# A change to a kernel

A Trainium2 kernel in Tile for eight cores. Each change is traced through the code before it is run; then its result is given, and at the end why.

## The inputs

From the reference program:

~~~python
kernel_name = 'mk_hybrid_d1_jaxref_r8_5f1b7d'
~~~

The reference program's inputs, by name, type and shape, before any split over the cores:

~~~text
L0_attn_a_x: bfloat16 [8, 512, 128]
L0_attn_a_w_qkv: bfloat16 [128, 384]
L0_attn_a_b_qkv: bfloat16 [384]
L0_attn_a_w_out: bfloat16 [128, 128]
L0_attn_a_b_out: bfloat16 [128]
L0_attn_a_ln_g: bfloat16 [128]
L0_attn_a_ln_b: bfloat16 [128]
L0_attn_b_Wq: bfloat16 [128, 128]
L0_attn_b_Wk: bfloat16 [128, 128]
L0_attn_b_Wv: bfloat16 [128, 128]
L0_attn_b_Wo: bfloat16 [128, 128]
L0_ffn_Wr: bfloat16 [8, 128]
L0_ffn_br: bfloat16 [8]
L0_ffn_W1: bfloat16 [8, 512, 128]
L0_ffn_b1: bfloat16 [8, 512]
L0_ffn_W2: bfloat16 [8, 128, 512]
L0_ffn_b2: bfloat16 [8, 128]
L0_ffn_ln_w: bfloat16 [128]
L0_ffn_ln_b: bfloat16 [128]
~~~

## The kernel

This version passes the check below.

~~~python
import numpy as np
import ml_dtypes
import concourse.bass as bass
import concourse.tile as tile
from concourse import mybir
F = mybir.dt.float32
B = mybir.dt.bfloat16
R = mybir.dt.float32r
ACT = mybir.ActivationFunctionType
ALU = mybir.AluOpType
AX = mybir.AxisListType
def input_shard_spec():
    return {"L0_attn_a_x": (("core_a", "core_b", "hbm"), None, None)}
def _consts():
    ident = np.eye(128, dtype=np.float32)
    cent = ident - 1.0 / 128.0
    blk = np.full((128, 128), -1e30, np.float32)
    for h in range(16):
        blk[8 * h:8 * h + 8, 8 * h:8 * h + 8] = 0.0
    caus = np.where(np.arange(128)[:, None] > np.arange(128)[None, :], -1e30, 0.0).astype(np.float32)
    fold = ident.copy()
    fold[:, 127] = -1.0
    fold[127, :] = 0.0
    return np.concatenate([ident, cent, fold.T, caus, blk, -ident[:, 0:8]], axis=1).astype(ml_dtypes.bfloat16)
def kernel(tc, ins, outs):
    nc = tc.nc
    V, A, G, T, S = nc.vector, nc.scalar, nc.gpsimd, nc.tensor, nc.sync
    I = {k[3:]: v for k, v in ins.items()}
    cb_d = nc.inline_tensor(_consts(), name="cb_np")
    with tc.sbuf_pool(name="per", bufs=1) as P, tc.sbuf_pool(name="wk", bufs=2) as W, \
            tc.psum_pool(name="big", bufs=2) as PB, tc.psum_pool(name="ac", bufs=1) as PA, tc.psum_pool(name="sm", bufs=1) as PS, \
            tc.psum_pool(name="half", bufs=2) as PY:
        def per(name, shape, dt):
            return P.tile(shape, dt, name=name)
        def view(t, shape):
            n = int(np.prod(shape[1:]))
            v = t[0:shape[0], 0:n]
            if len(shape) == 3:
                v = v.rearrange("p (a b) -> p a b", b=shape[2])
            return v
        def sm(shape, dt=F):
            return view(PS.tile([128, 512 if dt == F else 1024], dt, name="sm", tag="sm"), shape)
        def acc(shape):
            return view(PA.tile([128, 512], F, name="acc", tag="acc"), shape)
        def big(shape):
            return view(PB.tile([128, 1024], F, name="big", tag="big"), shape)
        def half(shape):
            return view(PY.tile([128, 512], F, name="half", tag="half"), shape)
        x = per("x", [128, 4, 128], B)
        cb = per("cb", [128, 648], B)
        wqkv = per("wqkv", [128, 384], B)
        gb = per("gb", [128, 2], B)
        brow = per("brow", [1, 512], B)
        wout = per("wout", [128, 128], B)
        w1n = per("w1n", [128, 32, 128], B)
        w1t = per("w1t", [128, 32, 128], B)
        w2t = per("w2t", [128, 4, 8, 128], B)
        wrn = per("wrn", [8, 128], B)
        brr = per("brr", [128, 8], B)
        b2p = per("b2p", [128, 128], B)
        lnwb = per("lnwb", [128, 2, 128], B)
        bw = per("bw", [128, 4, 128], B)
        row = lambda ap: ap.rearrange("(a d) -> a d", a=1)
        col = lambda ap: ap.rearrange("(p a) -> p a", a=1)
        zb = per("zb", [128, 512], B)
        G.memset(zb[:], 0.0)
        G.memset(brr[:], 0.0)
        G.memset(b2p[:], 0.0)
        S.dma_start(out=cb[:, 0:256], in_=cb_d[:, 0:256])
        A.dma_start(out=gb[:, 0:1], in_=col(I["attn_a_ln_g"]))
        S.dma_start(out=x[:], in_=I["attn_a_x"][0].rearrange("(h p b) d -> p h b d", p=128, b=2))
        A.dma_start(out=wqkv[:], in_=I["attn_a_w_qkv"][:, :])
        S.dma_start(out=gb[:, 1:2], in_=col(I["attn_a_ln_b"]))
        S.dma_start(out=brow[:, 0:384], in_=row(I["attn_a_b_qkv"]))
        S.dma_start(out=cb[:, 256:648], in_=cb_d[:, 256:648])
        S.dma_start_transpose(out=w1n[:].rearrange("p a b -> p (a b)"), in_=I["ffn_W1"].rearrange("e f d -> (e f) d"))
        S.dma_start(out=wout[:], in_=I["attn_a_w_out"][:, :])
        S.dma_start(out=brow[:, 384:512], in_=row(I["attn_a_b_out"]))
        S.dma_start(out=w1t[127:128, :, :], in_=I["ffn_b1"].rearrange("e (c p) -> (e c) p", p=128).unsqueeze(0))
        S.dma_start(out=wrn[:], in_=I["ffn_Wr"][:, :])
        S.dma_start(out=brr[127:128, :], in_=row(I["ffn_br"]))
        S.dma_start_transpose(out=w2t[:].rearrange("p c e h -> p c (e h)"), in_=I["ffn_W2"].rearrange("e h f -> (e h) f"))
        S.dma_start(out=b2p[0:8, :], in_=I["ffn_b2"][:, :])
        S.dma_start(out=lnwb[:, 0, :], in_=row(I["ffn_ln_w"]).broadcast_to([128, 128]))
        S.dma_start(out=lnwb[:, 1, :], in_=row(I["ffn_ln_b"]).broadcast_to([128, 128]))
        for i, n in enumerate(("Wq", "Wk", "Wv", "Wo")):
            S.dma_start(out=bw[:, i, :], in_=I["attn_b_" + n][:, :])
        identb, centb = cb[:, 0:128], cb[:, 128:256]
        unfoldb, causb, blkb = cb[:, 256:384], cb[:, 384:512], cb[:, 512:640]
        ident = per("ident", [128, 128], F)
        ones_row = per("ones_row", [1, 128], B)
        mhalf = per("mhalf", [128, 8], F)
        dum = per("dum", [128, 8], F)
        cwpad = per("cwpad", [128, 4, 128], B)
        vx = per("vx", [128, 4, 16, 9], B)
        wqP = per("wqP", [128, 512], R)
        wkP = per("wkP", [128, 512], R)
        wvt = per("wvt", [128, 128], R)
        wot = per("wot", [128, 128], B)
        wrt = per("wrt", [128, 8], R)
        xhb = [per("xhb%d" % h, [128, 256], B) for h in range(2)]
        xhr = [per("xhr%d" % h, [128, 256], R) for h in range(2)]
        xaT = per("xaT", [128, 512], R)
        kp = per("kp", [128, 4, 512], R)
        qs = per("qs", [128, 4, 512], R)
        x1 = per("x1", [128, 4, 128], F)
        x2 = [per("x2%d" % h, [128, 2, 128], F) for h in range(2)]
        x3 = [per("x3%d" % h, [128, 2, 128], F) for h in range(2)]
        x4 = [per("x4%d" % h, [128, 2, 128], B) for h in range(2)]
        every = [per("every%d" % h, [128, 8, 256], B) for h in range(2)]
        E = mybir.EngineType
        def rsqrt(out, in_):
            G.tensor_tensor(out=out, in0=in_, in1=mhalf[:, 0:in_.shape[1]], op=ALU.pow)
        class Stats:
            def __init__(self, blocks, eps, nm):
                n = len(blocks)
                st = W.tile([128, n, 6], F, name="st_" + nm, tag="st")
                self.ag = ag = W.tile([128, n, 2], F, name="ag_" + nm, tag="ag")
                ve = W.tile([128, n], F, name="ve_" + nm, tag="ve")
                self.rs = W.tile([128, n], F, name="rs_" + nm, tag="rs")
                for i, b in enumerate(blocks):
                    V.bn_stats(out=st[:, i, :], in_=b)
                for i in range(n):
                    V.bn_aggr(out=ag[:, i, :], in_=st[:, i, :])
                V.tensor_scalar(out=ve[:], in0=ag[:, :, 1], scalar1=eps, scalar2=None, op0=ALU.add)
                rsqrt(self.rs[:], ve[:])
        class Norm:
            def __init__(self, nm, xs):
                self.nm, self.xs = nm, xs
            def a(self):
                self.s = Stats([self.xs[:, b, :] for b in range(2)], 1e-5, self.nm)
            def b(self, eng=V):
                self.xh = W.tile([128, 2, 128], F, name="xh_" + self.nm, tag="xh")
                for b in range(2):
                    eng.tensor_scalar(out=self.xh[:, b, :], in0=self.xs[:, b, :], scalar1=self.s.ag[:, b, 0:1], scalar2=self.s.rs[:, b:b + 1],
                                    op0=ALU.subtract, op1=ALU.mult)
            def b_shift(self):
                self.sh = W.tile([128, 2], F, name="sh_" + self.nm, tag="sh")
                V.scalar_tensor_tensor(out=self.sh[:], in0=self.s.ag[:, :, 0], scalar=-1.0, in1=self.s.rs[:], op0=ALU.mult, op1=ALU.mult)
            def b_act(self):
                self.xh = W.tile([128, 2, 128], F, name="xh_" + self.nm, tag="xh")
                for b in range(2):
                    A.activation(self.xh[:, b, :], self.xs[:, b, :], ACT.Identity, scale=self.s.rs[:, b:b + 1], bias=self.sh[:, b:b + 1])
            def c(self):
                self.xp = sm([128, 256])
                for b in range(2):
                    T.transpose(self.xp[:, 128 * b:128 * b + 128], self.xh[:, b, :], ident[:])
        with tc.manual_schedule(engines={E.PE, E.Activation, E.DVE, E.Pool}):
            V.memset(mhalf[:], -0.5)
            V.memset(ones_row[:], 1.0)
            A.activation(dum[:], mhalf[:], ACT.Exp)
            for h in range(2):
                V.tensor_scalar(out=xhr[h][96:128, :], in0=zb[96:128, 0:256], scalar1=1.0, scalar2=None, op0=ALU.add)
                G.memset(xhb[h][96:128, :], 1.0)
            G.memset(cwpad[:], 0.0)
            wu = big([128, 1024])
            for k in range(6):
                T.matmul(wu[:, 512 * (k % 2):512 * (k % 2) + 512], lhsT=zb[:, 0:128], rhs=zb[:], start=True, stop=True)
            st = per("st_x", [128, 4, 6], F)
            ag = per("ag_x", [128, 4, 2], F)
            gf = per("gf", [128, 1], F)
            V.tensor_copy(gf[:], gb[:, 0:1])
            gc = per("gc", [128, 2, 128], B)
            V.tensor_scalar(out=gc[:, 0, :], in0=centb, scalar1=gf[:, 0:1], scalar2=None, op0=ALU.mult)
            V.scalar_tensor_tensor(out=gc[:, 1, :], in0=centb, scalar=gf[:, 0:1], in1=gc[:, 0, :], op0=ALU.mult, op1=ALU.subtract)
            for b in range(4):
                V.bn_stats(out=st[:, b, :], in_=x[:, b, :])
            for b in range(4):
                V.bn_aggr(out=ag[:, b, :], in_=st[:, b, :])
            v2 = per("v2", [128, 8], F)
            V.tensor_scalar(out=v2[:, 0:4], in0=ag[:, :, 1], scalar1=1.0 + 1e-5, scalar2=1e-10, op0=ALU.mult, op1=ALU.add)
            r2 = per("r2", [128, 8], F)
            rsqrt(r2[:, 0:2], v2[:, 0:2])
            rsqrt(r2[:, 2:4], v2[:, 2:4])
            xTp = sm([128, 512], B)
            for b in range(4):
                T.transpose(xTp[:, 128 * b:128 * b + 128], x[:, b, :], identb)
            T.matmul(wu[:, 0:512], lhsT=zb[:, 0:128], rhs=zb[:], start=True, stop=True)
            kvp, cbp = half([128, 256]), half([128, 256])
            for k in range(2):
                T.matmul(kvp, lhsT=gc[:, k, :], rhs=wqkv[:, 128:384], start=k == 0, stop=k == 1)
            xT = per("xT", [128, 512], B)
            A.copy(xT[:], xTp)
            wkv = per("wkv", [128, 2, 256], B)
            A.copy(wkv[:, 0, :], kvp)
            V.tensor_tensor(out=wkv[:, 1, :], in0=kvp, in1=wkv[:, 0, :], op=ALU.subtract)
            V.tensor_scalar(out=v2[:, 4:8], in0=ag[:, :, 1], scalar1=1e-5, scalar2=None, op0=ALU.add)
            rsqrt(r2[:, 4:8], v2[:, 4:8])
            kv = per("kv", [128, 4, 256], F)
            kvb = big([128, 4, 256])
            def kv_mm(k):
                for b in range(4):
                    T.matmul(kvb[:, b, :], lhsT=xT[:, 128 * b:128 * b + 128], rhs=wkv[:, k, :], start=k == 0 and b % 2 == 0, stop=k == 1, skip_group_check=True)
            kv_mm(0)
            kv_mm(1)
            T.matmul(cbp, lhsT=gb[:, 1:2].broadcast_to([128, 128]), rhs=wqkv[:, 128:384], start=True, stop=False)
            T.matmul(cbp, lhsT=ones_row[:], rhs=brow[:, 128:384], start=False, stop=True)
            ckv = per("ckv", [128, 256], F)
            A.copy(ckv[:], cbp)
            aqp = sm([128, 129])
            for k in range(2):
                T.matmul(aqp[:, 0:128], lhsT=wqkv[:, 0:128], rhs=gc[:, k, :], start=k == 0, stop=k == 1)
            T.matmul(aqp[:, 128:129], lhsT=wqkv[:, 0:128], rhs=gb[:, 1:2], start=True, stop=False)
            T.matmul(aqp[:, 128:129], lhsT=brow[:, 0:128], rhs=ones_row[:, 0:1], start=False, stop=True)
            aq = per("aq", [128, 130], F)
            A.copy(aq[:, 0:129], aqp)
            for b in range(4):
                V.scalar_tensor_tensor(out=kv[:, b, :], in0=kvb[:, b, :], scalar=r2[:, b:b + 1], in1=ckv[:], op0=ALU.mult, op1=ALU.add)
            ktv = acc([128, 128])
            for b in range(4):
                T.matmul(ktv, lhsT=kv[:, b, 0:128], rhs=kv[:, b, 128:256], start=b == 0, stop=b == 3)
            woutf = per("woutf", [128, 128], F)
            A.copy(woutf[:], wout[:])
            def w1_prep(q):
                wp = big([128, 8, 128])
                for k in range(2):
                    T.matmul(wp[:, 4 * k:4 * k + 4, :], lhsT=unfoldb, rhs=w1n[:, 8 * q + 4 * k:8 * q + 4 * k + 4, :], start=True, stop=True)
                A.copy(w1t[0:127, 8 * q:8 * q + 8, :], wp[0:127])
            def w1_half(k):
                wp = half([128, 4, 128])
                T.matmul(wp, lhsT=unfoldb, rhs=w1n[:, 4 * k:4 * k + 4, :], start=True, stop=True)
                V.tensor_copy(w1t[0:127, 4 * k:4 * k + 4, :], wp[0:127])
            sk = per("sk", [128, 128], F)
            V.tensor_tensor(out=sk[:], in0=ktv, in1=blkb, op=ALU.add)
            nmx = per("nmx", [128, 3], F)
            V.tensor_reduce(out=nmx[:, 0:1], in_=sk[:], axis=AX.X, op=ALU.max, negate=True)
            A.activation(sk[:], sk[:], ACT.Exp, bias=nmx[:, 0:1], accum_out=nmx[:, 1:2])
            xx = per("xx", [128, 4, 128], F)
            for b in range(2):
                V.tensor_scalar(out=xx[:, b, :], in0=x[:, b, :], scalar1=ag[:, b, 0:1], scalar2=r2[:, 4 + b:5 + b], op0=ALU.subtract, op1=ALU.mult)
            G.tensor_tensor(out=xx[:, 0:2], in0=xx[:, 0:2], in1=x[:, 0:2], op=ALU.add)
            V.reciprocal(nmx[:, 2:3], nmx[:, 1:2])
            V.tensor_scalar(out=sk[:], in0=sk[:], scalar1=nmx[:, 2:3], scalar2=None, op0=ALU.mult)
            w1_prep(0)
            w1_prep(1)
            atp = sm([128, 129])
            T.matmul(atp, lhsT=sk[:], rhs=aq[:, 0:129], start=True, stop=True)
            for b in range(2, 4):
                V.tensor_scalar(out=xx[:, b, :], in0=x[:, b, :], scalar1=ag[:, b, 0:1], scalar2=r2[:, 4 + b:5 + b], op0=ALU.subtract, op1=ALU.mult)
            G.tensor_tensor(out=xx[:, 2:4], in0=xx[:, 2:4], in1=x[:, 2:4], op=ALU.add)
            at = per("at", [128, 129], F)
            V.tensor_copy(at[:], atp)
            mp, cyp = half([128, 128]), half([128, 128])
            T.matmul(mp, lhsT=at[:, 0:128], rhs=woutf[:], start=True, stop=True)
            T.matmul(cyp, lhsT=at[:, 128:129].broadcast_to([128, 128]), rhs=woutf[:], start=True, stop=False)
            T.matmul(cyp, lhsT=ones_row[:], rhs=brow[:, 384:512], start=False, stop=True)
            mh = per("mh", [128, 2, 128], B)
            A.copy(mh[:, 0, :], mp)
            V.tensor_tensor(out=mh[:, 1, :], in0=mp, in1=mh[:, 0, :], op=ALU.subtract)
            hv = lambda t, h: t[:, 2 * h:2 * h + 2, :]
            cyb = cyp.unsqueeze(1).broadcast_to([128, 2, 128])
            V.tensor_tensor(out=xx[:, 0:2], in0=xx[:, 0:2], in1=cyb, op=ALU.add)
            ypp = big([128, 4, 128])
            for k in range(2):
                for b in range(4):
                    T.matmul(ypp[:, b, :], lhsT=xT[:, 128 * b:128 * b + 128], rhs=mh[:, k, :], start=k == 0 and b == 0, stop=k == 1, skip_group_check=True)
            wrp = acc([128, 8])
            T.matmul(wrp, lhsT=wrn[:], rhs=identb[0:8, 0:8], start=True, stop=False)
            T.matmul(wrp, lhsT=wrn[:, 127:128].broadcast_to([8, 128]), rhs=cb[0:8, 640:648], start=False, stop=False)
            T.matmul(wrp, lhsT=identb, rhs=brr[:], start=False, stop=True)
            A.activation(dum[:], mhalf[:], ACT.Gelu)
            w1_prep(2)
            class FFN:
                def __init__(f, nm, hf, xs, pool=False, be=3):
                    f.nm, f.hf, f.xs, f.pool, f.be = nm, hf, xs, pool, be
                    f.n = Norm(nm, xs)
                def evac_b(f, on_act=False):
                    (A.copy if on_act else V.tensor_copy)(xhb[f.hf][0:127, :], f.n.xp[0:127, :])
                def evac_r(f, on_act=False):
                    (A.copy if on_act else V.tensor_copy)(xhr[f.hf][0:127, :], f.n.xp[0:127, :])
                def router_a(f):
                    f.xb = W.tile([128, 2, 128], F, name="xb_" + f.nm, tag="xb")
                    G.tensor_tensor(out=f.xb[:], in0=f.xs, in1=lnwb[:, 1, :].unsqueeze(1).broadcast_to([128, 2, 128]), op=ALU.add)
                    f.lgp = sm([128, 2, 8])
                    for b in range(2):
                        T.matmul(f.lgp[:, b, :], lhsT=xhr[f.hf][:, 128 * b:128 * b + 128], rhs=wrt[:], start=True, stop=True)
                def router_b(f):
                    f.lg = W.tile([128, 2, 8], F, name="lg_" + f.nm, tag="lg")
                    f.mx = W.tile([128, 2, 8], F, name="mx_" + f.nm, tag="mx")
                    f.dd = W.tile([128, 3, 2], F, name="dd_" + f.nm, tag="dd")
                    f.cwa = W.tile([128, 2, 2, 8], F, name="cwa_" + f.nm, tag="cwa")
                    V.tensor_copy(f.lg[:], f.lgp)
                    for b in range(2):
                        V.max(out=f.mx[:, b, :], in_=f.lg[:, b, :])
                    V.tensor_tensor(out=f.dd[:, 0, :], in0=f.mx[:, :, 0], in1=f.mx[:, :, 1], op=ALU.subtract)
                    for k in range(2):
                        V.tensor_tensor(out=f.cwa[:, k], in0=f.lg[:], in1=f.mx[:, :, k:k + 1].broadcast_to([128, 2, 8]), op=ALU.is_ge)
                def router_c(f):
                    A.activation(f.dd[:, 1, :], f.dd[:, 0, :], ACT.Tanh, scale=0.5)
                    V.tensor_scalar(out=f.dd[:, 2, :], in0=f.dd[:, 1, :], scalar1=-0.5, scalar2=0.5, op0=ALU.mult, op1=ALU.add)
                    f.cw = W.tile([128, 2, 8], F, name="cw_" + f.nm, tag="cw")
                    for k in range(2):
                        V.tensor_tensor(out=f.cwa[:, k], in0=f.cwa[:, k], in1=f.dd[:, 1 + k, :].unsqueeze(2).broadcast_to([128, 2, 8]), op=ALU.mult)
                    V.tensor_tensor(out=f.cw[:], in0=f.cwa[:, 0], in1=f.cwa[:, 1], op=ALU.add)
                    V.tensor_copy(cwpad[:, 2 * f.hf:2 * f.hf + 2, 0:8], f.cw[:])
                def router_d(f):
                    ctp = sm([128, 256], B)
                    for b in range(2):
                        T.transpose(ctp[:, 128 * b:128 * b + 128], cwpad[:, 2 * f.hf + b, :], identb)
                    f.ct = W.tile([128, 256], B, name="ct_" + f.nm, tag="ct")
                    V.tensor_copy(f.ct[:], ctp)
                def bias(f):
                    zp = acc([128, 2, 128])
                    for b in range(2):
                        T.matmul(zp[:, b, :], lhsT=f.ct[:, 128 * b:128 * b + 128], rhs=b2p[:], start=True, stop=True)
                    V.tensor_tensor(out=f.z[:], in0=zp, in1=f.n.xh[:] if f.pool else f.z[:], op=ALU.add)
                def up(f, e):
                    h = big([128, 4, 256])
                    for c in range(4):
                        T.matmul(h[:, c, :], lhsT=w1t[:, 4 * e + c, :], rhs=xhb[f.hf][:], start=True, stop=True)
                    g = W.tile([128, 4, 256], B, name="g", tag="g", bufs=3)
                    A.activation(g[:], h, ACT.Gelu)
                    return g
                def down(f, e, g):
                    y = half([128, 2, 128])
                    for b in range(2):
                        for c in range(4):
                            T.matmul(y[:, b, :], lhsT=g[:, c, 128 * b:128 * b + 128], rhs=w2t[:, c, e, :], start=c == 0, stop=c == 3)
                    if f.pool and e < 7:
                        ym = W.tile([128, 2, 128], F, name="ym", tag="ym", bufs=4)
                        V.tensor_tensor(out=ym[:], in0=y, in1=f.cw[:, :, e:e + 1].broadcast_to([128, 2, 128]), op=ALU.mult)
                        G.tensor_tensor(out=f.z[:], in0=f.z[:], in1=ym[:], op=ALU.add)
                    else:
                        src = f.z if f.pool or e else f.n.xh
                        for b in range(2):
                            V.scalar_tensor_tensor(out=f.z[:, b, :], in0=y[:, b, :], scalar=f.cw[:, b, e:e + 1], in1=src[:, b, :], op0=ALU.mult, op1=ALU.add)
                def tail_a(f):
                    f.tail_s()
                    f.tail_z()
                def tail_s(f):
                    f.s = Stats([f.z[:, b, :] for b in range(2)], 1e-12, f.nm + "z")
                def tail_z(f):
                    f.zt = W.tile([128, 2, 128], F, name="zt_" + f.nm, tag="zt")
                    for b in range(2):
                        V.scalar_tensor_tensor(out=f.zt[:, b, :], in0=f.z[:, b, :], scalar=f.s.ag[:, b, 0:1], in1=lnwb[:, 0, :],
                                               op0=ALU.subtract, op1=ALU.mult)
                def tail_b(f, xo):
                    for b in range(2):
                        V.scalar_tensor_tensor(out=xo[:, b, :], in0=f.zt[:, b, :], scalar=f.s.rs[:, b:b + 1], in1=f.xb[:, b, :], op0=ALU.mult, op1=ALU.add)
            def ffn_pair(fs, first, hooks):
                us = [(f, e) for f in fs for e in range(8)]
                gs = {}
                def up(i):
                    if i < 16:
                        f, e = us[i]
                        gs[i] = f.up(e)
                up(0)
                up(1)
                for st in first:
                    st()
                for i, (f, e) in enumerate(us):
                    up(i + 2)
                    for st in hooks.get(i - 0.5, ()):
                        st()
                    if e == 0:
                        f.z = W.tile([128, 2, 128], F, name="z_" + f.nm, tag="z")
                    if f.pool and e == 0:
                        f.bias()
                    f.down(e, gs.pop(i))
                    if not f.pool and e == f.be:
                        f.bias()
                    for st in hooks.get(i, ()):
                        st()
            class Prep(Norm):
                def __init__(self, hf, xs):
                    super().__init__("b%d" % hf, xs)
                    self.hf = hf
                    self.hs = slice(256 * hf, 256 * hf + 256)
                def d(self, on_act=False):
                    (A.copy if on_act else V.tensor_copy)(xaT[:, self.hs].rearrange("d (p b) -> d b p", b=2), self.xp.rearrange("d (b p) -> d b p", b=2))
                def strips(self, is_k, g0, ps=None, gn=2):
                    w, dst = (wkP, kp) if is_k else (wqP, qs)
                    pp = (ps or sm)([128, gn, 256])
                    for k in range(gn):
                        T.matmul(pp[:, k, :], lhsT=w[:, 128 * (g0 + k):128 * (g0 + k) + 128], rhs=xaT[:, self.hs], start=True, stop=True)
                    self.ev = lambda on_act=True: (A.copy if on_act else V.tensor_copy)(dst[:, g0:g0 + gn, self.hs], pp)
                def vals(self):
                    vp = sm([128, 2, 128])
                    for b in range(2):
                        blk = 2 * self.hf + b
                        T.matmul(vp[:, b, :], lhsT=xaT[:, 128 * blk:128 * blk + 128], rhs=wvt[:], start=True, stop=True)
                    for b in range(2):
                        A.copy(vx[:, 2 * self.hf + b, :, 0:8], vp[:, b, :].rearrange("p (h r) -> p h r", r=8))
            nu = [0]
            class Attn:
                def __init__(self, hf):
                    self.hf = hf
                def start(self):
                    self.pvt = acc([128, 288])
                    T.matmul(self.pvt, lhsT=zb[:, 0:128], rhs=zb[:, 0:288], start=True, stop=False, skip_group_check=True)
                def unit(self, blk, i, pre):
                    nj = blk + 1
                    n = 128 * nj
                    gn = (4, 2, 1, 1)[blk]
                    g0, s0 = gn * (i // 2), 2 * (i % 2)
                    b = blk % 2
                    qb = slice(128 * blk, 128 * blk + 128)
                    nu[0] += 1
                    joint = nu[0] % 3 != 0
                    if joint:
                        t = PB.tile([128, 2, 512], F, name="big", tag="big")[:, :, 0:gn * n].rearrange("p s (g k) -> p s g k", g=gn)
                        o = [t[:, 0], t[:, 1]]
                    else:
                        o = [half([128, gn, n]), half([128, gn, n])]
                    for u in range(2):
                        T.matmul(o[u][:, :, 128 * blk:n], lhsT=causb, rhs=identb.unsqueeze(1).broadcast_to([128, gn, 128]), start=True, stop=False, skip_group_check=True)
                    for k in range(gn):
                        for u in range(2):
                            s = s0 + u
                            T.matmul(o[u][:, k, :], lhsT=qs[32 * s:32 * s + 8, g0 + k, qb], rhs=kp[32 * s:32 * s + 8, g0 + k, 0:n],
                                     start=False, stop=k == gn - 1, skip_group_check=True)
                    for p in pre:
                        p()
                    mn = W.tile([128, 2, 4], F, name="mn", tag="mn", bufs=6)
                    if joint:
                        V.tensor_reduce(out=mn[:, :, 0:gn], in_=t, axis=AX.X, op=ALU.max, negate=True)
                    else:
                        for u in range(2):
                            V.tensor_reduce(out=mn[:, u, 0:gn], in_=o[u], axis=AX.X, op=ALU.max, negate=True)
                    def soft():
                        self.soft(blk, i, o, mn)
                    return soft
                def soft(self, blk, i, o, mn):
                    nj = blk + 1
                    n = 128 * nj
                    gn = (4, 2, 1, 1)[blk]
                    g0, s0 = gn * (i // 2), 2 * (i % 2)
                    b = blk % 2
                    pt = W.tile([128, 1024], B, name="pt", tag="pt", bufs=6)
                    ptT = W.tile([128, 8, 128], B, name="ptT", tag="ptT", bufs=8)
                    pv = pt[:, 0:2 * gn * n].rearrange("p (s g k) -> p s g k", s=2, g=gn)
                    for u in range(2):
                        for k in range(gn):
                            A.activation(pv[:, u, k, :], o[u][:, k, :], ACT.Exp, bias=mn[:, u, k:k + 1])
                    S.dma_start_transpose(out=ptT[:, 0:2 * gn * nj, :], in_=pt[:, 0:2 * gn * n])
                    def prod():
                        for u in range(2):
                            for k in range(gn):
                                hh = 4 * (g0 + k) + s0 + u
                                for j in range(nj):
                                    T.matmul(self.pvt[:, 144 * b + 9 * hh:144 * b + 9 * hh + 9], lhsT=ptT[:, (u * gn + k) * nj + j, :], rhs=vx[:, j, hh, :],
                                             start=False, stop=False, skip_group_check=True)
                    prods.append(prod)
                def e1(self):
                    pv3 = self.pvt.rearrange("p (h r) -> p h r", r=9)
                    rc = W.tile([128, 32], F, name="rc", tag="rc")
                    V.reciprocal(rc[:], pv3[:, :, 8])
                    self.ob = W.tile([128, 2, 128], B, name="ob", tag="ob")
                    V.tensor_tensor(out=self.ob[:].rearrange("p a (h r) -> p (a h) r", r=8), in0=pv3[:, :, 0:8], in1=rc[:].unsqueeze(2).broadcast_to([128, 32, 8]), op=ALU.mult)
                def e2(self):
                    self.otp = sm([128, 256], B)
                    for b in range(2):
                        T.transpose(self.otp[:, 128 * b:128 * b + 128], self.ob[:, b, :], identb)
                def e3(self, on_act=False):
                    self.ot = W.tile([128, 256], B, name="ot", tag="ot")
                    (A.copy if on_act else V.tensor_copy)(self.ot[:], self.otp)
                def e4(self):
                    ov = self.ot[:].rearrange("d (p b) -> d b p", b=2)
                    self.yp = sm([128, 2, 128])
                    for b in range(2):
                        T.matmul(self.yp[:, b, :], lhsT=ov[:, b, :], rhs=wot[:], start=True, stop=True)
                def e5(self):
                    V.tensor_tensor(out=x3[self.hf][:], in0=self.yp, in1=x2[self.hf][:], op=ALU.add)
            def fill(n, ps=sm):
                o = ps([128, 512])
                for k in range(n):
                    T.matmul(o, lhsT=identb, rhs=w1n[:, 0:4, :], start=True, stop=True)
            def attn_w_prep():
                bwp = sm([128, 512], B)
                for i in range(4):
                    T.transpose(bwp[:, 128 * i:128 * i + 128], bw[:, i, :], identb)
                for w, c, k in ((wqP, 0, float(8 ** -0.5)), (wkP, 128, 1.0)):
                    V.tensor_scalar(out=w[:].rearrange("p (h t r) -> p h t r", t=4, r=8)[:, :, 0, :],
                                    in0=bwp[:, c:c + 128].rearrange("p (h r) -> p h r", r=8),
                                    scalar1=k, scalar2=None, op0=ALU.mult)
                V.tensor_copy(wvt[:], bwp[:, 256:384])
                V.tensor_copy(wot[:], bwp[:, 384:512])
            def send(h):
                with tc.collective(replica_groups=[list(range(8))], shared_outs=[every[h][:]], sems=1) as cc:
                    (recv,) = cc.sems
                    cc.remote_dma_broadcast_einops(every[h][:], x4[h][:].rearrange("p a b -> p (a b)"), remote_sem=recv, repeat="R p f -> S p R f")
                    cc.wait_inc(recv, 16, acquire=[every[h][:]])
                S.dma_start(out=outs[0].rearrange("r (h p b) d -> h p r (b d)", p=128, b=2)[h], in_=every[h][:])
            f0, f1 = FFN("f0", 0, hv(x1, 0)), FFN("f1", 1, hv(x1, 1), True)
            def x1_out(b):
                V.scalar_tensor_tensor(out=x1[:, b, :], in0=ypp[:, b, :], scalar=r2[:, b:b + 1], in1=xx[:, b, :], op0=ALU.mult, op1=ALU.add)
            x1_out(0)
            x1_out(1)
            f0.n.a()
            V.tensor_copy(wrt[:], wrp)
            V.tensor_tensor(out=xx[:, 2:4], in0=xx[:, 2:4], in1=cyb, op=ALU.add)
            V.tensor_copy(ident[:], identb)
            fill(4, acc)
            f0.n.b()
            f0.n.c()
            x1_out(2)
            x1_out(3)
            f1.n.a()
            f0.evac_b(True)
            f0.evac_r(True)
            def consts():
                for w in (wqP, wkP):
                    G.tensor_scalar(out=w[:], in0=zb[:], scalar1=1.0, scalar2=None, op0=ALU.mult)
                V.memset(vx[:], 1.0)
            p0, p1 = Prep(0, x2[0]), Prep(1, x2[1])
            ffn_pair([f0, f1], [f0.router_a, f0.router_b, f1.n.b, f0.router_c], {
                0: [f1.n.c, f1.evac_b, lambda: f1.evac_r(True), lambda: w1_half(6)],
                1: [f0.router_d, lambda: w1_half(7)],
                2: [f1.router_a, f1.router_b],
                3: [f1.router_c],
                4: [consts],
                5: [f1.router_d],
                6: [attn_w_prep],
                7: [f0.tail_a],
                8: [lambda: f0.tail_b(x2[0])],
                9: [p0.a],
                10: [p0.b],
                12: [p0.c, p0.d],
                13: [lambda: p0.strips(True, 0), lambda: p0.ev(False)],
                14: [lambda: p0.strips(False, 0, acc), lambda: p0.ev(), lambda: p0.strips(True, 2), lambda: p0.ev()],
                15: [lambda: p0.strips(False, 2, acc), lambda: p0.ev()],
            })
            a0, a1 = Attn(0), Attn(1)
            g0, g1 = FFN("g0", 0, x3[0][:], be=5), FFN("g1", 1, x3[1][:])
            prods, softs = [], []
            def U(blk, i, pre=(), misc=(), depth=4):
                softs.append((a0 if blk < 2 else a1).unit(blk, i, pre))
                for m in misc:
                    m()
                if len(softs) > 1:
                    softs.pop(0)()
                if len(prods) > depth:
                    prods.pop(0)()
            def pop(n):
                for _ in range(min(n, len(prods))):
                    prods.pop(0)()
            def flush():
                while prods:
                    prods.pop(0)()
            ev = lambda: p1.ev()
            U(1, 0, [f1.tail_a], [p0.vals])
            U(1, 1, [lambda: f1.tail_b(x2[1]), p1.a])
            U(1, 2, [p1.b])
            U(1, 3, [], [p1.c])
            evs = []
            def T_(is_k, g0, ps):
                p1.strips(is_k, g0, ps)
                evs.append(p1.ev)
            def evac():
                while evs:
                    evs.pop(0)(False)
            U(0, 0, [p1.d], [lambda: T_(True, 0, sm), lambda: T_(False, 0, acc)])
            U(0, 1, [evac], [a0.start, lambda: T_(True, 2, sm)])
            U(2, 0, [evac], [lambda: T_(False, 2, sm)])
            U(2, 1, [evac], [p1.vals])
            U(2, 2)
            U(2, 3)
            U(2, 4)
            U(2, 5, [a0.e1], depth=9)
            U(2, 6, [], [a1.start, a0.e2, lambda: a0.e3(True)])
            U(2, 7, [], [a0.e4])
            U(3, 0, [a0.e5, g0.n.a])
            U(3, 1)
            U(3, 2, [g0.n.b_shift], [g0.n.b_act])
            U(3, 3, [], [g0.n.c, lambda: g0.evac_b(True), lambda: g0.evac_r(True)])
            U(3, 4, [], [g0.router_a])
            U(3, 5, [g0.router_b], [g0.router_c])
            U(3, 6)
            U(3, 7)
            softs.pop(0)()
            pop(2)
            fill(6)
            ffn_pair([g0, g1], [lambda: pop(1)], {
                0: [g0.router_d],
                1: [flush, a1.e1],
                1.5: [a1.e2, a1.e3],
                2: [a1.e4, a1.e5, g1.n.a],
                3.5: [g1.n.b],
                4.5: [g1.n.c, g1.evac_b],
                5: [lambda: g1.evac_r(True)],
                6: [g1.router_a, g1.router_b],
                7: [g1.router_c, g0.tail_s],
                8: [g0.tail_z],
                9: [lambda: g0.tail_b(x4[0][:]), lambda: send(0), g1.router_d],
            })
            g1.tail_a()
            g1.tail_b(x4[1][:])
            send(1)
~~~

## The check

Each version is built for the chip and then run in the instruction-level simulator with its race detector on. The run must end, and the outputs must be finite and agree with the reference within bounds. A version can fail by a data race, a semaphore race, a deadlock, NaN or inf, wrong values, a read of memory that it has not written, or a refusal by the build. The simulator fills memory that was never written with NaN and refuses most reads of bytes that still belong to an earlier tile. Tile gives a tile its slot at its first write; tiles of one tag take their slots in the order in which the code first writes them, while other ready work may be reordered; a deadlock over slots is found when the kernel is built. The race detector takes semaphore waits and drains, with what follows from them, as order. Queue order serves between TensorE's matmuls and transposes, except in the row-tile case below; on another engine it does not order a compute instruction's write after an earlier compute instruction's read, whatever the distance. It also counts as data races, when nothing orders them, two engines on one PSUM bank and 32-partition quadrant, reads included; two matmuls from different row tiles of one tiling mode into one bank and quadrant; and two Pool instructions in which different Q7 cores both read or both write the same 16 partitions, the cores being counted from each operand's start partition. A wait on an engine's compute instruction covers its earlier compute instructions. Most reads of SBUF or PSUM bytes last written under another tensor's name are refused, padding included.

## Change 1, to the kernel above

~~~diff
--- before.py
+++ after.py
@@ -316,7 +316,7 @@
                     for b in range(2):
                         for c in range(4):
                             T.matmul(y[:, b, :], lhsT=g[:, c, 128 * b:128 * b + 128], rhs=w2t[:, c, e, :], start=c == 0, stop=c == 3)
-                    if f.pool and e < 7:
+                    if f.pool and e < 6:
                         ym = W.tile([128, 2, 128], F, name="ym", tag="ym", bufs=4)
                         V.tensor_tensor(out=ym[:], in0=y, in1=f.cw[:, :, e:e + 1].broadcast_to([128, 2, 128]), op=ALU.mult)
                         G.tensor_tensor(out=f.z[:], in0=f.z[:], in1=ym[:], op=ALU.add)
@@ -503,23 +503,6 @@
                     G.tensor_scalar(out=w[:], in0=zb[:], scalar1=1.0, scalar2=None, op0=ALU.mult)
                 V.memset(vx[:], 1.0)
             p0, p1 = Prep(0, x2[0]), Prep(1, x2[1])
-            ffn_pair([f0, f1], [f0.router_a, f0.router_b, f1.n.b, f0.router_c], {
-                0: [f1.n.c, f1.evac_b, lambda: f1.evac_r(True), lambda: w1_half(6)],
-                1: [f0.router_d, lambda: w1_half(7)],
-                2: [f1.router_a, f1.router_b],
-                3: [f1.router_c],
-                4: [consts],
-                5: [f1.router_d],
-                6: [attn_w_prep],
-                7: [f0.tail_a],
-                8: [lambda: f0.tail_b(x2[0])],
-                9: [p0.a],
-                10: [p0.b],
-                12: [p0.c, p0.d],
-                13: [lambda: p0.strips(True, 0), lambda: p0.ev(False)],
-                14: [lambda: p0.strips(False, 0, acc), lambda: p0.ev(), lambda: p0.strips(True, 2), lambda: p0.ev()],
-                15: [lambda: p0.strips(False, 2, acc), lambda: p0.ev()],
-            })
             a0, a1 = Attn(0), Attn(1)
             g0, g1 = FFN("g0", 0, x3[0][:], be=5), FFN("g1", 1, x3[1][:])
             prods, softs = [], []
@@ -531,6 +514,25 @@
                     softs.pop(0)()
                 if len(prods) > depth:
                     prods.pop(0)()
+            ffn_pair([f0, f1], [f0.router_a, f0.router_b, f1.n.b, f0.router_c], {
+                0: [f1.n.c, f1.evac_b, lambda: f1.evac_r(True), lambda: w1_half(6)],
+                1: [f0.router_d, lambda: w1_half(7)],
+                2: [f1.router_a, f1.router_b],
+                3: [f1.router_c],
+                4: [consts],
+                5: [f1.router_d],
+                6: [attn_w_prep],
+                7: [f0.tail_a],
+                8: [lambda: f0.tail_b(x2[0])],
+                8.5: [p0.a],
+                9: [p0.b],
+                10: [p0.c, p0.d],
+                11: [lambda: p0.strips(True, 0), lambda: p0.ev(False)],
+                12: [lambda: p0.strips(False, 0, acc), lambda: p0.ev()],
+                13: [lambda: p0.strips(True, 2), lambda: p0.ev(False), lambda: p0.strips(False, 2, acc), lambda: p0.ev()],
+                14: [p0.vals, lambda: U(1, 0)],
+                15: [lambda: A.activation(dum[:], mhalf[:], ACT.Exp)],
+            })
             def pop(n):
                 for _ in range(min(n, len(prods))):
                     prods.pop(0)()
@@ -538,10 +540,9 @@
                 while prods:
                     prods.pop(0)()
             ev = lambda: p1.ev()
-            U(1, 0, [f1.tail_a], [p0.vals])
-            U(1, 1, [lambda: f1.tail_b(x2[1]), p1.a])
-            U(1, 2, [p1.b])
-            U(1, 3, [], [p1.c])
+            U(1, 1, [f1.tail_a])
+            U(1, 2, [lambda: f1.tail_b(x2[1]), p1.a])
+            U(1, 3, [p1.b])
             evs = []
             def T_(is_k, g0, ps):
                 p1.strips(is_k, g0, ps)
@@ -549,11 +550,12 @@
             def evac():
                 while evs:
                     evs.pop(0)(False)
-            U(0, 0, [p1.d], [lambda: T_(True, 0, sm), lambda: T_(False, 0, acc)])
-            U(0, 1, [evac], [a0.start, lambda: T_(True, 2, sm)])
-            U(2, 0, [evac], [lambda: T_(False, 2, sm)])
-            U(2, 1, [evac], [p1.vals])
-            U(2, 2)
+            U(0, 0, [], [p1.c])
+            U(0, 1, [p1.d], [lambda: T_(True, 0, sm), lambda: T_(False, 0, acc)], depth=5)
+            evac()
+            U(2, 0, [], [a0.start, lambda: T_(True, 2, sm)])
+            U(2, 1, [evac], [lambda: T_(False, 2, sm)])
+            U(2, 2, [evac], [p1.vals])
             U(2, 3)
             U(2, 4)
             U(2, 5, [a0.e1], depth=9)
~~~

### Trace

1. The hunks, in order.
 - `down`: `e < 7` becomes `e < 6`. Expert 6 of the pooled `f1` now accumulates `f.z` on Vector (tags `ym`, `z`, `half`).
 - The first `ffn_pair` call moves below `U`. Its hooks move earlier: `p0.a` 8.5, `p0.b` 9, `p0.c`/`p0.d` 10, strips 11 to 13, `p0.vals` and `U(1, 0)` at 14, and an added Exp into `dum` at 15 (tags `sm`, `acc`, `xh`, `big`; `kp`, `qs`, `vx`).
 - `U(1, 1)` to `U(1, 3)` carry the work formerly one unit later.
 - `U(0, 0)` to `U(2, 2)`: `p1.c`, `p1.d`, the strips, `a0.start` and `p1.vals` each move later. `U(0, 1)` gets `depth=5`, and a bare `evac()` is added (tags `sm`, `acc`; lists `prods`, `evs`).

2. The `down` hunk. For `f1`, e=0..5 go Vector `ym`, then Pool adds into `f.z`. For e=6 and 7, `src = f.z` and Vector writes `f.z[:, b, :]`. Is Vector's e=6 ordered after Pool's e=5? Both touch the tile `f.z`, so Tile places the semaphore. Operands are PSUM `y`, an SBUF scalar and SBUF `f.z`: one tensor input from PSUM, which the Trainium skill's PSUM page allows Vector. `ym` simply has one user fewer.

3. The moved call. `U`, `softs`, `prods`, `a0` and `p0` now exist before it. The lambda calls `U(1, 0)` at i=14, where `softs`, `prods` and `nu` are defined. `up(15)` was issued at i=13, so `big` for `U(1, 0)` follows two FFN tiles whose Gelu reads were already issued. `nu`=1 gives `joint`. `softs` has length 1 and nothing is popped.

4. The `p0` inputs. `x2[0]` is written at hook 8; 8.5 runs in trip i=9, after it. `p0.b` comes at 9, `p0.c`/`p0.d` at 10, strips K0 at 11 (evacuated), Q0 at 12 in `acc` (evacuated), K2 in `sm` and Q2 in `acc` at 13 (both evacuated), then `vals`. `U(1, 0)` reads `qs`/`kp` group 0 and 1, both written. `acc` was last held by `f1.bias` at i=8. `xh_b0` takes the slot of `xh_f0`, whose readers are long issued. `vx` was filled by `consts` at 4, before `vals`. The added Exp writes `dum` again on the same engine and reads `mhalf`, set at the start.

5. The `p1` side. `f1.tail_a` comes before `f1.tail_b`, `p1.a`, `p1.b`; `p1.c` in `U(0, 0)`; `p1.d` before the strips in `U(0, 1)`. The bare `evac()` copies K0 and Q0 before `U(2, 0)`, which needs group 0. K2 is evacuated in `U(2, 1)` and Q2 in `U(2, 2)`; `U(2, 4)` is the first to need group 2. `acc` holding Q0 is evacuated before `a0.start` in `U(2, 0)`. No unwritten bytes here.

6. With `a0.start` one unit later, do all products of `a0` still precede `a0.e1`? `U` runs the unit (and `pre`), `misc`, then one `softs.pop(0)()`, which appends one product, then at most one `prods.pop(0)()`. Counting the old order:
 - `U(1, 1)` to `U(0, 0)` leave 4 products. `U(0, 1)` makes 5, over depth 4, and pops (1,0).
 - `U(2, 0)` to `U(2, 4)` pop (1,1), (1,2), (1,3), (0,0), (0,1). Six are done, so `a0.e1` in `U(2, 5)` has everything.

7. The new order:
 - After `U(0, 0)`: 4 products.
 - `U(0, 1)`, depth 5: soft(0,0) makes 5, and 5 > 5 is false, so no pop.
 - `U(2, 0)`: soft(0,1) makes 6, pops (1,0).
 - `U(2, 1)` pops (1,1); `U(2, 2)` pops (1,2); `U(2, 3)` pops (1,3); `U(2, 4)` pops (0,0).
 - `U(2, 5, [a0.e1], depth=9)`: `a0.e1` runs in `pre` with (0,1) still in the list. Then soft(2,4) makes 6, not over 9, so no pop.
 No other `pop` or `flush` runs in between. Product (0,1) is therefore written after `a0.e1`.

8. What `a0.e1` reads. For block 0, i=1: gn=4, g0=0, s0=2, so hh = 4k+2+u, that is heads 2, 3, 6, 7, 10, 11, 14, 15. Their columns of `pvt`, including the denominator column 8, hold only the zeros of `a0.start`. `V.reciprocal` of 0 and then 0 times that would be a NaN, if the kernel ran.

9. Does it get that far? `U(2, 6, [], [a1.start, ...])` executes `misc` before its pop. `a1.start` calls `acc([128, 288])`, tag `acc`, `bufs=1`, and its first write is the zero matmul on TensorE. That slot is held by `a0.pvt`. After `misc`, soft(2,5) makes 7 products, over 4, and `prods.pop(0)()` is (0,1), whose `self` is `a0`: TensorE matmuls into `a0.pvt`.

10. The cycle. A tile's release depends on all its accessors, so the slot of `a0.pvt` is free only after product (0,1). `tc.manual_schedule` names `E.PE`, so TensorE keeps the written order: the zero matmul of `a1.pvt` stands before product (0,1). The former waits for the slot that only the latter, behind it on the same engine, frees. No reordering is available to break this, and a second buffer does not exist.

11. The rest. Later units have the same order as before; `flush` and `a1.e1` pop what remains. Nothing earlier was found to fail.

12. Ranking. The slot cycle on `acc` is certain and is found when the kernel is built. The zero denominators would give NaN only in a run, which comes later. The forecast is a deadlock at the build, caused by the product list being one pop short before `a0.e1` and `a1.start`.

Verdict before the run: it deadlocks (chance of passing: 3 in 100).

### Result

The version deadlocked.

~~~text
concourse.bass_interp.DeadlockException: Deadlock detected!
Tile acc_1088 (needed by I-1089, InstMatmult from kernel.py::390) is waiting for a slot of tag 'acc' (without tag= or offset=, a tile's tag is its name) of pool 'ac' (bufs=1); all of that tag's slots are held by acc_947.
If the tiles on a line above must be live at the same time, raise bufs= for their tag or give some of them another tag.
Core 0, ins I-1091, InstMatmult from kernel.py::453 deadlocked waiting for instruction I-1089, InstMatmult from kernel.py::390 to start in instruction I-1091
Core 0, ins I-1092, InstMatmult from kernel.py::453 deadlocked waiting for instruction I-1091, InstMatmult from kernel.py::453 to start in instruction I-1092
Core 0, ins I-1094, InstTensorCopy from kernel.py::456 deadlocked waiting for instruction I-1091, InstMatmult from kernel.py::453 to complete in instruction I-1094
Core 0, ins I-1094, InstTensorCopy from kernel.py::456 deadlocked waiting for instruction I-1092, InstMatmult from kernel.py::453 to complete in instruction I-1094
Core 0, ins I-1097, InstActivation from kernel.py::434 deadlocked waiting for instruction I-1094, InstTensorCopy from kernel.py::456 to start in instruction I-1097
Core 0, ins I-1098, InstActivation from kernel.py::434 deadlocked waiting for instruction I-1097, InstActivation from kernel.py::434 to start in instruction I-1098
Core 0, ins I-1099, InstDmaTransposeAnt from kernel.py::435 deadlocked waiting for instruction I-1097, InstActivation from kernel.py::434 to complete in instruction I-1099
Core 0, ins I-1099, InstDmaTransposeAnt from kernel.py::435 deadlocked waiting for instruction I-1098, InstActivation from kernel.py::434 to complete in instruction I-1099
Core 0, ins I-1100, InstMatmult from kernel.py::441 deadlocked waiting for instruction I-1092, InstMatmult from kernel.py::453 to start in instruction I-1100
Core 0, ins I-1101, InstMatmult from kernel.py::441 deadlocked waiting for i
~~~

## Trying a fix

Steps 7, 9 and 10 found this: `acc_947` is `a0.pvt`, `acc_1088` is `a1.pvt`, and I-1089 at line 390 is its zero matmul. The repair must issue product (0, 1) before `a0.e1`; `pop(1)` ahead of `U(2, 5)` does so and also cures step 8's zero denominators.

~~~diff
--- before.py
+++ after.py
@@ -559,4 +559,5 @@
             U(2, 3)
             U(2, 4)
+            pop(1)
             U(2, 5, [a0.e1], depth=9)
             U(2, 6, [], [a1.start, a0.e2, lambda: a0.e3(True)])
~~~

After `U(2, 4)` five products are left; `pop(1)` takes (0, 1), leaving four, all of `a1`, as in the passing order. `U(2, 5)` makes five without a pop, and `U(2, 6)` pops (2, 0) after `a1.start`. At most six products wait, within eight `ptT` slots. No new tile is added. The moved `p0` and `p1` work, never run past the build, is the remaining risk, though its slots and evacuations recount cleanly. Chance of passing: 91 in 100.

The patched version passed the check.

The pass confirms that one more pop before `U(2, 5)` ends the deadlock and that no second fault fails the check; the patched version was not run on a chip. It cures the fault and keeps every line of the change, giving up the later place of product (0,1) on TensorE. A `pop(1)` after `U(2, 0)` would serve by the count. The change's other hunks were not tested alone.

## Why change 1 failed

`PA` has `bufs=1`, and a tile's slot is freed only after its last accessor; this release rule is how Tile works. So every product of `a0` has to be issued before `a1.start`. Before the change the same `a1.start` line was protected by `U(0, 1)` popping at depth 4, which put (0,1) out in `U(2, 4)`.

On a chip. The build stops while the instructions are being ordered, so no program exists and nothing reaches a chip.

The trace in hindsight. Steps 7, 9 and 10 decide it, and their counts hold: five products after `U(2, 4)`, six after `U(2, 5)`, seven before the pop of (0,1).

Step 1 is false: "`U(1, 1)` to `U(1, 3)` carry the work formerly one unit later". That work, `f1.tail_a` to `p1.b`, formerly stood one unit earlier. Nothing rests on it. Step 11 is false in saying that `a1.e1` pops products: `e1` only reads `pvt`, and what remains is popped by the later `U` calls, `pop(2)`, `pop(1)` and `flush`. Nothing rests on that either.

Step 10 takes the fixed order from the name `tc.manual_schedule` and its engine list, an inference; the message's start-waits among TensorE instructions support it.

The NaN of step 8 was never reached in a run; the patched version lacks that fault, because `pop(1)` puts (0,1) before `a0.e1`.

To carry over. When a change alters a queue's depth or moves units that feed it, recount the pops and check that every deferred product into a single-buffered accumulator is issued before the accumulator is read and before the next tile of its tag is first written.
